# A change to a kernel

A Trainium2 kernel in raw Bass. Each change is traced through the code before it is run; then its result is given, and at the end why.

## The inputs

From the reference program:

~~~python
kernel_name = 'mk_macaron_d1_jaxref_r4_6fc6ba'
~~~

The reference program's inputs, by name, type and shape:

~~~text
L0_attn_x: float32 [16, 512, 256]
L0_attn_q_w1: float32 [256, 256]
L0_attn_q_b1: float32 [256]
L0_attn_q_w2: float32 [256, 256]
L0_attn_q_b2: float32 [256]
L0_attn_k_w1: float32 [256, 256]
L0_attn_k_b1: float32 [256]
L0_attn_k_w2: float32 [256, 256]
L0_attn_k_b2: float32 [256]
L0_attn_v_w: float32 [256, 256]
L0_attn_v_b: float32 [256]
L0_attn_g_w: float32 [256, 256]
L0_attn_g_b: float32 [256]
L0_attn_p_w: float32 [256, 256]
L0_attn_p_b: float32 [256]
L0_ffn_router_weight: float32 [16, 256]
L0_ffn_e_bias: float32 [16]
L0_ffn_gate_w: float32 [16, 128, 256]
L0_ffn_up_w: float32 [16, 128, 256]
L0_ffn_down_w: float32 [16, 256, 128]
L0_ffn_sh_gate_w: float32 [256, 256]
L0_ffn_sh_up_w: float32 [256, 256]
L0_ffn_sh_down_w: float32 [256, 256]
~~~

## The kernel

This version passes the check below. Parts that the changes do not touch are left out, as marked.

~~~python
from collections import Counter
from contextlib import ExitStack
import concourse.bass as bass
from concourse import mybir
ALU = mybir.AluOpType
ACT = mybir.ActivationFunctionType
F32 = mybir.dt.float32
F16 = mybir.dt.float16
I32 = mybir.dt.int32
U32 = mybir.dt.uint32
AX_X = mybir.AxisListType.X
P = 128
SEQS, TOK, D = 16, 512, 256
TT = TOK // P
KT = D // P
HEADS, HD = 16, 16
ATT_SCALE = HD ** -0.5
E, TOPK, GROUPS, TOPG = 16, 4, 4, 2
EG = E // GROUPS
SHARED = 2
NE = E + SHARED
ROUTE_SCALE = 2.5
HALF = 0.5
LN_EPS = 1e-5
J16 = 16
Q32 = TOK // J16
W_SCALE = 64.0
INV_W = 1.0 / W_SCALE
SENTINEL = -1.0e38
MARK = 1.0e38
PADS = 8 - TOPK
SMALL = 16 * 5
ROWS = 16 * 4
K1, Q1, V, G = range(4)
K2, Q2 = range(2)
# ... lines 36 to 43 stand in the diff
RING_W = 8
RING_S = 3
RING_F = 1
OLDER, PER_SEQ = 0.9, 0.01
LATE, FILL, LAST, SUMS = 1.5, 1.2, 1.6, 1.4
OWN_XTF = 2 * SEQS - 1
RING_P = 3
RING_Y = 6
RING_H = 3
GATES, DOWNS, SIDES = 2, 1, 4
SWITCH = 1.3
ROUTE_STEPS = 27
ROUTED_AT, BASE_AT, IDX_AT = 16, 18, 21
DENSE_STEPS = 20
MIX_STEPS = 4
TABLE_STEPS = 35
CONSTS = 30
def stages():
    out, tile = [], 0
    for ffn in range(2):
        left = [r for r in SPARSE if r // SEQS == ffn]
        assert len(left) == sum(CHUNKS[ffn])
        for i, n in enumerate(CHUNKS[ffn]):
            big = n * TOK * TOPK // BIG - E
            small = (n * TOK * TOPK - big * BIG + E * (SLOT - 1)) // SLOT
            assert big >= 0 and big % 2 == 0 and small <= 4 * QUADS
            tiles = big + 2 * QUADS
            region = SLOT + TOK * max(chunks[i] for chunks in CHUNKS if i < len(chunks))
            out.append(dict(routings=left[:n], region=region, buffer=i, big=big, tile=tile, tiles=tiles))
            left, tile = left[n:], tile + tiles
    return out
def unit_tables():
    units = []
    for st in stages():
        n, entry_big, entry_small = st["tiles"] // 2, 0, st["big"]
        for i in range(n):
            quad = (i + 1) * QUADS // n > i * QUADS // n
            units.append((True, entry_small, 4) if quad else (False, entry_big, 2))
            entry_small, entry_big = entry_small + 4 * quad, entry_big + 2 * (not quad)
    return units
def routed_before(r):
    dense = sum(d < r for d in DENSE)
    return ROUTE_STEPS * (r - dense) + DENSE_STEPS * dense
def sparse_before(r):
    return sum(s < r for s in SPARSE)
def scatters_before(r, ring, i):
    return sum(s < r and s % ring == i for s in SPARSE)
class Plan:
    WEIGHT = dict(
        SP=dict(wload=0.5, load=0.5, store=0.5, zero_rows=1.0, xload=2.6, ystore=0.5),
        PE=dict(turn_w=0.5, small=0.4, turnR=0.95, logits=0.75, rank=0.25, turn_tab=0.3, gate=1.36, up=1.36, down=0.89, dense_down=0.89,
                turnA=0.95, proj=2.65, second=3.5, gproj=1.36, kv=1.85, z=0.5, apply=1.85, regroup=0.95, out=4.4),
        ACT=dict(small_hi=0.6, w_hi=0.6, w_copy=0.6, norm=2.1, normA=2.1, xs_hi=1.05, xtf_hi=1.03, xtf_lo=1.03, sigmoid=0.9,
                 silu=0.62, yev=0.62, xta_hi=1.2, gelu=2.0, absolute=1.05, exp=2.1, ln=2.1, gate_gelu=1.9, ot=1.6),
        POOL=dict(rootR=1.7, rootA=1.7, scatter=5.1, gather=5.1),
        DVE=dict(small_lo=0.6, w_lo=0.69, group_p=0.5, stats=1.85, xs_lo=1.25, scores=0.8, groups=1.85, experts=2.3,
                 slots=1.5, weights=2.2, table_cols=7.5, table=0.3, prod=0.7, shared_sum=0.7, combine=3.3,
                 statsA=1.85, xta_lo=1.4, add_bias=1.4, gate_bias=0.7, finish=1.25,
                 dense_weights=1.6, dense_sum=1.1, kv_mask=0.45, mix=3.0, gate_out=1.45, residual=1.4))
    MOVES = dict(wload=0.8, load=1.6, store=1.6, zero_rows=5.5, xload=3.2, ystore=0.85, scatter=1.7, gather=1.7)
    TABLE = dict(sigmoid=("exp", "gelu", "silu"), silu=("silu",), gelu=("gelu",), gate_gelu=("gelu",), exp=("exp",), ln=("ln",))
    RANK = dict(down=0, dense_down=0, silu=0, yev=0, prod=0, rootR=0, rootA=0)
    EARLY = ("stats", "norm", "xs_hi", "xs_lo", "turnR", "xtf_hi", "xtf_lo", "logits", "sigmoid", "scores", "groups",
             "experts", "rank", "slots", "weights")
    MIDDLE = ("gather", "combine", "statsA", "normA", "turnA", "xta_hi", "xta_lo", "proj", "gelu", "second", "add_bias",
              "absolute", "exp", "ln", "finish", "kv", "kv_mask", "z", "mix", "apply", "gate_out", "regroup", "ot", "out",
              "residual", "gproj", "gate_bias", "gate_gelu")
    ROUTING = ("stats", "norm", "xs_hi", "xs_lo", "turnR", "xtf_hi", "xtf_lo", "logits", "sigmoid", "scores", "groups",
               "experts", "rank", "slots", "scatter")
    TAKES = dict(turnA=2, proj=2, second=2, gproj=1, kv=1, z=1, apply=2, regroup=2, out=2, turnR=2, logits=1,
                 rank=1, dense_down=1, turn_w=1, small=1, turn_tab=1)
    GIVES = dict(xta_lo=("turnA", ("xta_lo_done",) * 2, lambda k, b: 2 * k + b + 1),
                 gelu=("proj", ("gelu_done",) * 2, lambda k, b: 2 * k + b + 1),
                 add_bias=("second", ("kq_biased",) * 2, lambda k, b: 2 * k + b + 1),
                 gate_bias=("gproj", ("gate_biased",), lambda k, b: k + 1),
                 kv_mask=("kv", ("kv_masked",), lambda k, b: k + 1),
                 mix=("z", ("mix_step",), lambda k, b: MIX_STEPS * k + 1),
                 gate_out=("apply", ("og_done",) * 2, lambda k, b: TT * k + 2 * b + 2),
                 residual=("out", ("x2_done",) * 2, lambda k, b: 2 * k + b + 1),
                 xtf_lo=("turnR", ("xtf_hi_done", "xtf_lo_done"), lambda k, b: k + 1),
# ... lines 124 to 158 left out
    def home(self, r):
        return ("R1", r) if r < SEQS else ("C1", r - SEQS)
# ... lines 161 to 164 left out
    def stage_of(self, r):
        return next(q for q, st in enumerate(self.stage) if r in st["routings"])
    def stage_of_tile(self, t):
        return next(q for q, st in enumerate(self.stage) if st["tile"] <= t < st["tile"] + st["tiles"])
    def piece(self, name, key, *before):
        p = name, key
        self.begin[p], self.missing[p] = 0.0, 0
        for b in before:
            if b in self.ended:
                self.begin[p] = max(self.begin[p], self.ended[b])
            else:
                self.missing[p] += 1
                self.followers.setdefault(b, []).append(p)
        if not self.missing[p]:
            self.open.append(p)
# ... lines 180 to 186 left out
    def lay_out(self):
        piece = self.piece
        for n in range(self.n_weights):
            pw = n == self.n_weights - 1
            piece("wload", n, *[("next", "wload", n - 1)] * (n > 0), *[("turn_w", n - RING_W)] * (n >= RING_W))
# ... lines 192 to 203 left out
        for r in range(2 * SEQS):
# ... lines 205 to 212 left out
        for n in range(SEQS):
            self.attention_pieces(n)
            self.sum_pieces("C1", n, n)
            self.sum_pieces("C2", n, SEQS + n)
            piece("store", ("C2", n), *self.summed(SEQS + n))
        piece("gate", 0)
    def summed(self, c):
        if c in DENSE:
            return [("dense_sum", (c, E - 1, b)) for b in range(2)]
        return [("combine", (c, 1))]
    def route_pieces(self, r):
        piece, was = self.piece, r > 0
        if r < SEQS:
            piece("load", ("R1", r), *[("next", "load", ("R1", r - 1))] * was)
        piece("stats", r, ("load", ("R1", r)) if r < SEQS else ("residual", r - SEQS), *[("norm", r - 1)] * was)
        piece("rootR", r, ("stats", r))
        piece("norm", r, ("rootR", r), *[("xs_lo", r - 1)] * was)
        piece("xs_hi", r, ("norm", r), *[("scatter", (r - RING_S, TT - 1))] * (r - RING_S in SPARSE),
              *[("turnR", r - RING_S)] * (r >= RING_S))
        piece("xs_lo", r, ("xs_hi", r))
        piece("turnR", r, ("xs_lo", r), *[("turnR", r - 1)] * was,
              *([("gproj", (SEQS - 1, 1))] if r == OWN_XTF else
                [("xtf_read", r - RING_F), ("logits", r - RING_F)] * (r >= RING_F)))
        piece("xtf_hi", r, ("turnR", r))
        piece("xtf_lo", r, ("turnR", r))
        piece("logits", r, ("xtf_hi", r), ("xtf_lo", r), ("small_lo", 0))
        piece("sigmoid", r, ("logits", r), *[("dense_weights" if r - 1 in DENSE else "weights", r - 1)] * was)
        piece("scores", r, ("sigmoid", r))
        piece("groups", r, ("scores", r))
        piece("experts", r, ("groups", r))
        if r in DENSE:
            piece("dense_weights", r, ("experts", r))
            return
        piece("rank", r, ("experts", r))
        q = self.stage_of(r)
        new = q > 0 and r == self.stage[q]["routings"][0]
        piece("slots", r, ("rank", r), *[("table_cols", q - 1)] * new)
        piece("weights", r, ("slots", r))
        for t in range(TT):
            piece("scatter", (r, t), ("slots", r), *[("next", "scatter", (r, t - 1) if t else (SPARSE[sparse_before(r) - 1], TT - 1))] * (was or t > 0))
        piece("store", ("R", r), ("shared_sum", (r, 1)))
    def sum_pieces(self, kind, n, c):
        if c in DENSE:
            return
        st = self.stage[self.stage_of(c)]
        self.piece("load", (kind, n), ("ystore", st["tile"] + st["tiles"] - 1), ("store", ("R", c)),
                   *[("next", "load", (kind, n - 1))] * (n > 0))
        for t in range(TT):
            self.piece("gather", (c, t), ("load", (kind, n)), *[("next", "gather", (c, t - 1))] * (t > 0))
        for b in range(2):
            self.piece("combine", (c, b), ("gather", (c, 2 * b + 1)), *[("combine", (c, 0))] * b)
    def attention_pieces(self, n):
        piece, was = self.piece, n > 0
        piece("statsA", n, ("combine", (n, 1)), *[("normA", n - 1)] * was)
        piece("rootA", n, ("statsA", n))
        piece("normA", n, ("rootA", n), *[("apply", n - 1)] * was)
        piece("turnA", n, ("normA", n), *[("gproj", (n - 1, 1))] * was)
        piece("xta_hi", n, ("turnA", n))
        piece("xta_lo", n, ("xta_hi", n))
        for i in range(3):
            piece("proj", (n, i), *([("proj", (n, i - 1))] if i else [("xta_lo", n), ("w_copy", self.n_weights - 1)]),
                  *[("second", (n - 1, i))] * (was and i < 2))
            piece("gelu", (n, i), ("proj", (n, i)))
        for i in range(2):
            piece("second", (n, i), ("gelu", (n, i)), *[("kv", n - 1)] * was, *[("second", (n, 0))] * i)
            piece("add_bias", (n, i), ("second", (n, i)))
            piece("absolute", (n, i), ("add_bias", (n, i)), *[("out" if i else "regroup", n - 1)] * was, *[("absolute", (n, 0))] * i)
            piece("finish", (n, i), ("ln", n), *[("finish", (n, 0))] * i)
            piece("gproj", (n, i), ("xta_lo", n), *[("gate_out", n - 1)] * was, *[("gproj", (n, 0))] * i)
            piece("gate_bias", (n, i), ("gproj", (n, i)))
        piece("exp", n, ("absolute", (n, 0)), ("absolute", (n, 1)))
        piece("ln", n, ("exp", n))
        piece("gate_gelu", n, ("gate_bias", (n, 0)), ("gate_bias", (n, 1)))
        piece("kv", n, ("finish", (n, 1)))
        piece("kv_mask", n, ("kv", n))
        piece("z", n, ("kv_mask", n))
        piece("mix", n, ("z", n))
        piece("apply", n, ("mix", n), ("gelu", (n, 2)), ("gate_gelu", n), ("finish", (n, 1)))
        piece("gate_out", n, ("apply", n))
        piece("regroup", n, ("gate_out", n))
        for b in range(2):
            piece("ot", (n, b), ("regroup", n), *[("ot", (n, 0))] * b)
        piece("out", n, ("ot", (n, 1)))
        piece("residual", n, ("out", n))
    def xload_piece(self, p):
        q = self.stage_of_tile(2 * p)
        last = self.stage[q]["routings"][-1]
        self.piece("xload", p, ("table", q), ("scatter", (last, TT - 1)), ("zero_rows", self.stage[q]["buffer"]),
                   *[("next", "xload", p - 1)] * (p > 0))
    def unit_pieces(self, g, unit):
        piece, kind, i = self.piece, *unit[:2]
        freed = self.h_freed_by.get(g - RING_H)
        piece("silu", g, ("gate", g), *[freed] * (g >= RING_H))
        piece("up", g, ("gate", g), *[("prod", g - 1)] * (g > 0))
        piece("prod", g, ("up", g), ("silu", g))
        piece("gate", g + 1, ("up", g), *[("silu", g + 1 - GATES)] * (g + 1 >= GATES))
        if unit[0] == "shared" and unit[2] == 0:
            self.h_freed_by[g] = "down", (g + 1, 1)
            return
        self.h_freed_by[g] = ("dense_down", (i, unit[2], 1)) if kind == "dense" else ("down", (g, 1))
        for b in range(2):
            if kind == "dense":
                e = unit[2]
                piece("dense_down", (i, e, b), ("prod", g), *[("dense_down", (i, e, 0))] * b)
                piece("dense_sum", (i, e, b), ("dense_down", (i, e, b)),
                      ("dense_sum", (i, e - 1, b)) if e else ("shared_sum", (i, b)))
                continue
            before = self.evicts[-DOWNS:][:1] if len(self.evicts) >= DOWNS else []
            self.y_free[g, b] = before[0] if before else None
            piece("down", (g, b), ("prod", g), *before, *[("down", (g, 0))] * b)
            if kind == "pair":
                t = 2 * i + b
                piece("yev", t, ("down", (g, b)), *[("ystore", t - RING_Y)] * (t >= RING_Y), *[("next", "yev", t - 1)] * (t > 0))
                piece("ystore", t, ("yev", t), *[("next", "ystore", t - 1)] * (t > 0))
                self.evicts.append(("yev", t))
            else:
                piece("shared_sum", (i, b), ("down", (g, b)))
                self.evicts.append(("shared_sum", (i, b)))
    def unit_for(self, at):
        if self.units and self.units[-1][0] == "shared" and self.units[-1][2] == 0:
            return at, ("shared", self.units[-1][1], 1)
        best = None
        r, p = self.next_shared, self.next_pair
        if r < 2 * SEQS and ("xtf_lo", r) in self.ended and ("xtf_hi", r) in self.ended and ("w_copy", 2) in self.ended:
            best = max(at, self.ended["xtf_lo", r], self.ended["xtf_hi", r], self.ended["w_copy", 2]), ("shared", r, 0)
        if p < self.pairs and ("xload", p) in self.ended and ("w_copy", self.n_ffn - 1) in self.ended:
            start = max(at, self.ended["xload", p], self.ended["w_copy", self.n_ffn - 1])
            if best is None or start < best[0]:
                best = start, ("pair", p)
        d, e = self.next_dense
        if d < len(DENSE) and self.next_shared > DENSE[d] and ("dense_weights", DENSE[d]) in self.ended:
            start = max(at, self.ended["dense_weights", DENSE[d]])
            if best is None or start < best[0]:
                best = start, ("dense", DENSE[d], e)
        return best
    def rank(self, p):
        name, key = p
        if name == "gate" or name == "up":
            unit = self.unit_now[key] if name == "gate" else self.units[key]
            return LATE if unit[0] == "shared" else FILL if unit[0] == "pair" else LAST
        n = key[0] if isinstance(key, tuple) else key
        if name in self.MIDDLE:
            return SUMS if n >= SEQS else OLDER + PER_SEQ * n
        if name in self.ROUTING and n >= SEQS:
            return OLDER + PER_SEQ * (n - SEQS)
        if name in self.EARLY and key < SEQS:
            return LATE
        return self.RANK.get(name, 1)
    def could_begin(self, p):
        name, key = p
        at = max(self.free[self.engine[name]], self.begin[p])
        if name in self.TABLE and self.table not in self.TABLE[name]:
            at += SWITCH
        if name in self.TAKES:
            n = self.TAKES[name]
            if len(self.idle) < n:
                return None
            return max([at] + [i[3] for i in self.idle[:n]])
        if name == "load":
            spare = 1 if key[0] == "R1" or ("load", ("R1", SEQS - 1)) in self.ended else 2
            return max(at, self.rooms[0][1]) if len(self.rooms) >= spare else None
        if name == "gather" and key[1] % 2 == 0:
            return max(at, self.halves[0][2]) if self.halves else None
        if name == "gate":
            best = self.unit_for(at)
            if best is None:
                return None
            at, self.unit_now[key] = best
        return at
    def put_in_order(self):
        while self.open:
            best = None
            for p in self.open:
                at = self.could_begin(p)
                if at is not None and (best is None or (at, self.rank(p)) < best[:2]):
                    best = at, self.rank(p), p
            if best is None:
                assert self.open == [("gate", len(self.units))], self.open
# ... lines 391 to 395 left out
        assert not any(self.missing.values()) and len(self.units) == self.pairs + 4 * SEQS + E * len(DENSE)
    def put(self, p, at):
# ... lines 398 to 406 left out
        if name in ("gate", "up"):
            unit = self.unit_now[key] if name == "gate" else self.units[key]
# ... lines 409 to 429 left out
        if name == "store":
            kind, n = key
            stay = self.home(n) if kind == "R" else key if SEQS + n in SPARSE else self.home(SEQS + n)
# ... lines 433 to 439 left out
        if name == "gate":
# ... lines 441 to 452 left out
        self.happened(("next", *p), end)
# ... lines 454 to 459 left out
def macaron(nc, x, q_w1, q_b1, q_w2, q_b2, k_w1, k_b1, k_w2, k_b2, v_w, v_b, g_w, g_b, p_w, p_b,
            router_w, e_bias, gate_w, up_w, down_w, sh_gate_w, sh_up_w, sh_down_w, out):
    ctx = ExitStack()
    with ctx:
# ... lines 464 to 498 left out
        before = sb("before", [P, GROUPS, GROUPS])
        after = sb("after", [P, GROUPS, GROUPS])
# ... lines 501 to 546 left out
        idx = sb("idx", [P, SEQS, TT, TOPK], U32)
        comb = sb("comb", [P, SEQS, TT, TOPK])
        dense_comb = sb("dense_comb", [P, len(DENSE), TT, E])
# ... lines 550 to 572 left out
        h = sb("h", [P, RING_H, TOK])
# ... lines 574 to 576 left out
        gate = sb("gate", [P, TT, D])
# ... lines 578 to 601 left out
        xr = nc.dram_tensor("xr", [2 * SEQS, TOK, D], F32)
# ... lines 603 to 649 left out
        silu_done = sem("silu_done")
        prod_done = sem("prod_done")
# ... lines 652 to 726 left out
        def side_is_free(pe, taker, key, b=0):
            _, freed, n, _ = plan.banks[taker, key][b]
            if freed is not None:
                pe.wait_ge(counts[freed], n)
        def stay_of(r):
            return plan.stays[plan.home(r)]
        def stay_of_sum(c):
            return stay_of(c) if c in DENSE else plan.stays["C1", c] if c < SEQS else plan.stays["C2", c - SEQS]
# ... lines 735 to 740 left out
        def combined(engine, c):
            if c in DENSE:
# ... lines 743 to 759 left out
        def xtf_read(r):
            return plan.units.index(("dense", r, E - 1)) + 1 if r in DENSE else shared_over(r)
        def xtf_of(r):
            return xta if r == OWN_XTF else xtf[:, r % RING_F]
        def xtf_is_free(act, r):
            if r == OWN_XTF:
                act.wait_ge(gproj_done, 2 * SEQS)
# ... lines 767 to 779 left out
        def _(sp):
# ... lines 781 to 794 left out
            def load(key):
# ... lines 796 to 801 left out
                else:
                    r = n if kind == "C1" else SEQS + n
# ... lines 804 to 806 left out
            def store(key):
# ... lines 808 to 811 left out
                else:
                    stay, dst = stay_of_sum(SEQS + n), oview[n]
                    combined(sp, SEQS + n)
# ... lines 815 to 856 left out
        def _(pe):
# ... lines 858 to 975 left out
            def down(key):
# ... lines 977 to 986 left out
                for j in range(2):
                    dst = down_ps[nth("down", key) % DOWNS][:, j * D:(j + 1) * D]
                    if kind == "pair":
# ... lines 990 to 992 left out
                        last = pe.matmul(dst, h[:, g % RING_H, c], w, start=True, stop=True)
                    else:
                        c = slice((2 * b + j) * P, (2 * b + j + 1) * P)
                        for s in range(SHARED):
                            last = pe.matmul(dst, h[:, (g - 1 + s) % RING_H, c], dn[:, E + s, :],
                                             start=(s == 0), stop=(s == SHARED - 1))
                last.then_inc(down_done, 1)
            def dense_down(key):
# ... lines 1001 to 1004 left out
                for j in range(2):
                    c = slice((2 * b + j) * P, (2 * b + j + 1) * P)
                    last = pe.matmul(side("dense_down", key)[:, j * D:(j + 1) * D], h[:, g % RING_H, c], dn[:, e, :],
# ... lines 1008 to 1103 left out
            plan.walk(dict(turn_w=turn_w, small=small, turnR=turnR, logits=logits, rank=rank, turn_tab=turn_tab,
                           gate=gate_, up=up, down=down, dense_down=dense_down, turnA=turnA, proj=proj, second=second_, gproj=gproj,
                           kv=kv_, z=z, apply=apply, regroup=regroup, out=out_))
        @block.scalar
        def _(act):
# ... lines 1109 to 1137 left out
            def normA(n):
                if n:
                    act.wait_ge(apply_done, 2 * n)
                normalise(0, n, stay_of(SEQS + n), xna).then_inc(xna_done, 1)
# ... lines 1142 to 1161 left out
            def silu(g):
                act.wait_ge(gate_done, g + 1)
                if g >= RING_H:
                    name, key = plan.h_freed_by[g - RING_H]
                    act.wait_ge(dense_downed if name == "dense_down" else down_done, nth(name, key) + 1)
                act.activation(h[:, g % RING_H], gate_ps[g % GATES][:], ACT.Silu, scale=INV_W).then_inc(silu_done, 1)
# ... lines 1168 to 1204 left out
            def gate_gelu(n):
                for b in range(2):
                    act.wait_ge(gate_biased, 2 * n + b + 1)
                    act.activation(gate[:, 2 * b:2 * b + 2], gate[:, 2 * b:2 * b + 2], ACT.Gelu).then_inc(gate_ready, 1)
# ... lines 1209 to 1215 left out
            plan.walk(dict(small_hi=small_hi, w_hi=w_hi, w_copy=w_copy, norm=norm, normA=normA, xs_hi=xs_hi, xtf_hi=xtf_hi,
                           xtf_lo=xtf_lo, sigmoid=sigmoid, silu=silu, yev=yev, xta_hi=xta_hi, gelu=gelu,
                           absolute=absolute, exp=exp, ln=ln, gate_gelu=gate_gelu, ot=ot_))
        @block.gpsimd
        def _(pool):
# ... lines 1221 to 1279 left out
            def scatter(key):
# ... lines 1281 to 1286 left out
                for k in range(TOPK):
                    pool.indirect_dma_start(
                        out=xd[buffer_of[q]][:, :], out_offset=bass.IndirectOffsetOnAxis(ap=idx[:, r % SEQS, t, k:k + 1], axis=0),
                        in_=xs[:, r % RING_S, t].rearrange("p h d -> p (h d)"), in_offset=None).then_inc(scattered[r % RING_S], 16)
            def gather(key):
# ... lines 1292 to 1299 left out
                for j in range(TOPK):
                    pool.indirect_dma_start(
                        out=yg[:, half, t % 2, j].bitcast(U32), out_offset=None, in_=yd[buffer_of[q]][:, :],
                        in_offset=bass.IndirectOffsetOnAxis(ap=idx[:, c % SEQS, t, j:j + 1], axis=0)
# ... lines 1304 to 1306 left out
        def _(dve):
# ... lines 1308 to 1341 left out
            def stats(r):
                if r < SEQS:
                    stay_loaded(dve, stay_of(r))
                else:
                    dve.wait_ge(x2_done, 2 * (r - SEQS) + 2)
# ... lines 1347 to 1349 left out
            def statsA(n):
# ... lines 1351 to 1353 left out
                moments(0, n, stay_of(SEQS + n))
# ... lines 1355 to 1406 left out
            def slots_(r):
# ... lines 1408 to 1420 left out
                route_link(r, IDX_AT, dve.tensor_scalar(idx[:, r % SEQS], slot8[:, :, 0:TOPK], -1.0, None, ALU.add))
            def weights_(r):
# ... lines 1423 to 1430 left out
                route_link(r, 27, dve.scalar_tensor_tensor(
                    out=comb[:, r % SEQS], in0=weight[:], scalar=ROUTE_SCALE * HALF * INV_W,
                    in1=wrec[:].unsqueeze(2).broadcast_to([P, TT, TOPK]), op0=ALU.mult, op1=ALU.mult))
            def dense_weights(r):
# ... lines 1435 to 1439 left out
                route_link(r, DENSE_STEPS, dve.scalar_tensor_tensor(
                    out=dense_comb[:, DENSE.index(r)], in0=slots[:], scalar=ROUTE_SCALE * HALF * INV_W,
# ... lines 1442 to 1501 left out
            def prod(g):
                dve.wait_ge(up_done, g + 1)
                dve.wait_ge(silu_done, g + 1)
                dve.scalar_tensor_tensor(out=h[:, g % RING_H], in0=up_ps[:], scalar=INV_W, in1=h[:, g % RING_H],
# ... lines 1506 to 1514 left out
            def dense_sum(key):
# ... lines 1516 to 1521 left out
                for j in range(2):
                    t = 2 * b + j
                    part = rows(stay_of(r))[:, t, :]
                    dve.scalar_tensor_tensor(out=part, in0=side("dense_down", key)[:, j * D:(j + 1) * D],
                                             scalar=dense_comb[:, DENSE.index(r), t, e:e + 1], in1=part,
                                             op0=ALU.mult, op1=ALU.add).then_inc(dense_done, 1)
            def combine(key):
# ... lines 1529 to 1534 left out
                for j in range(TOPK):
                    for par in range(2):
# ... lines 1537 to 1540 left out
                        dve.scalar_tensor_tensor(out=part, in0=yg[:, half, par, j], scalar=comb[:, c % SEQS, t, j:j + 1], in1=part,
# ... lines 1542 to 1555 left out
            def gate_bias(key):
# ... lines 1557 to 1560 left out
                unscale(side("gproj", key), gate[:, 2 * b:2 * b + 2], 0, gate_biased)
# ... lines 1562 to 1583 left out
            def gate_out(n):
                dve.wait_ge(gate_ready, 2 * n + 2)
                dve.wait_ge(kq_summed, 2 * n + 2)
                for t in range(TT):
                    dve.wait_ge(apply_done, 2 * n + t // 2 + 1)
                    dve.tensor_tensor(og[:, :, :, t, :].rearrange("p a h n -> p h a n"),
                                      by_head(side("apply", n, t // 2)[:, (t % 2) * D:(t % 2 + 1) * D]), by_head(gate[:, t, :]),
                                      ALU.mult).then_inc(og_done, 1)
            def residual(n):
                combined(dve, n)
                for h in range(2):
                    dve.wait_ge(project_done, 2 * n + h + 1)
                    part = flat(rows(stay_of(SEQS + n))[:, 2 * h:2 * h + 2])
# ... lines 1597 to 1606 left out
def kernel(**inputs):
# ... lines 1608 to 1617 left out
    args.append(nc.dram_tensor("out_dram", (SEQS, TOK, D), F32, kind="ExternalOutput").ap())
# ... lines 1619 to 1621 left out
~~~

## The check

Each version is built for the chip and then run in the instruction-level simulator with its race detector on. The run must end, and the outputs must be finite and agree with the reference within bounds. A version can fail by a data race, a semaphore race, a deadlock, NaN or inf, wrong values, a read of memory that it has not written, or a refusal by the build. The simulator fills memory that was never written with NaN and refuses most reads of bytes that still belong to an earlier tile. The race detector takes semaphore waits and drains, with what follows from them, as order. Queue order serves between TensorE's matmuls and transposes, except in the row-tile case below; on another engine it does not order a compute instruction's write after an earlier compute instruction's read, whatever the distance. It also counts as data races, when nothing orders them, two engines on one PSUM bank and 32-partition quadrant, reads included; two matmuls from different row tiles of one tiling mode into one bank and quadrant; and two Pool instructions in which different Q7 cores both read or both write the same 16 partitions, the cores being counted from each operand's start partition. A wait on an engine's compute instruction covers its earlier compute instructions. Most reads of SBUF or PSUM bytes last written under another tensor's name are refused, padding included.

## Change 1, to the kernel above

~~~diff
--- before.py
+++ after.py
@@ -36,8 +36,8 @@
 SLOT, BIG = 128, 256
 QUADS = 12
 ROW = 2 * D
-CHUNKS = ((4, 6, 6), (5, 5, 4))
-DENSE = (2 * SEQS - 2, 2 * SEQS - 1)
+CHUNKS = ((4, 6, 6), (6, 5, 4))
+DENSE = (2 * SEQS - 1,)
 SPARSE = tuple(r for r in range(2 * SEQS) if r not in DENSE)
 NC = max(len(chunks) for chunks in CHUNKS)
 RING_X = 4
~~~

### Trace

1. Diff inventory, one hunk.
 - `CHUNKS` second row goes from (5, 5, 4) to (6, 5, 4). It touches `stages()`, `unit_tables()`, the DRAM buffers indexed by `buffer`, tile and pair counts, and the `ystore` and `xload` numbering.
 - `DENSE` goes from (30, 31) to (31,). It touches `SPARSE`, the shape and index of `dense_comb`, `idx`/`comb` slot 14, `xs` slot 0, the stay of C2 14, `xr[30]`, the `xtf` ring, and the counts from `routed_before` and `sparse_before`.

2. Do the build asserts hold? `SPARSE` has 31 entries: 16 with r // 16 == 0, and 16..30, which is 15. Row sums are 4+6+6 = 16 and 6+5+4 = 15. The new n = 6: 6·512·4 = 12288; big = 12288 // 256 − 16 = 32, even; small = (12288 − 8192 + 16·127) // 128 = 6128 // 128 = 47, within 4·12 = 48. For n = 5, big = 24 and small = 47; for n = 4, big = 16 and small = 47. `assert big >= 0 and big % 2 == 0 and small <= 4 * QUADS` holds.

3. Tiles per stage become 40, 56, 56 and 56, 48, 40: 296 in all against 288, or 148 pairs. Stage 3 has 28 units, of which 12 are quads and 16 are pairs: 16·2 = 32 big entries and 12·4 = 48 small entries, exactly `big` and `4 * QUADS`. Per-stage sizes equal those already used by stages 1 and 2, so no single-stage table outgrows an existing one.

4. Does buffer 0 still fit? `region=SLOT + TOK * max(...)` takes the max over both rows: max(4, 6) gives 128 + 3072 = 3200, against 2688. An expert receives at most 512 rows per routing, 3072 for six, plus 128. Buffers 1 and 2 already have 3200. The allocation of `xd` and `yd` is left out, as is the extent of `zero_rows`. Stage 0 and stage 3 both get the same region from the max, so their layouts agree, as with 4 and 5.

5. Can stage 3 scatter into buffer 0 while stage 0 reads it? Routing 16 needs residual(0), after `combine (0, 1)`, whose gather follows a load that waits for `ystore` of stage 0's last tile. All stage 0 loads of x precede that.

6. `dense_comb = sb("dense_comb", [P, len(DENSE), TT, E])` is [128, 1, 4, 16], 256 bytes smaller. The writer uses `DENSE.index(r)` = 0 for r = 31, and `dense_sum` reads index 0. No index 1 remains in the printed lines.

7. Routing 30 now runs rank, slots, weights and scatter. `idx[:, 30 % 16]` is slot 14, last read by gathers of c = 14. Is that overwrite ordered? stats(30) waits `x2_done` ≥ 2·14 + 2 = 30; residual(14) follows combine(14), which consumes those gathers. The same chain, through ACT and PE, separates `comb` slot 14's reads from weights(30).

8. `xs` slot 30 % 3 = 0 was last scattered by r = 27, in `SPARSE`, so the plan orders xs_hi(30) after scatter (27, 3). Routing 31 uses slot 1, last scattered by 28. `scatters_before` counts membership in `SPARSE`, not a literal.

9. `route_link` counts: r = 30 starts at 27·30 = 810 and r = 31 at 27·31 = 837, with 20 dense steps. `sigmoid` 31 has `weights` 30 as predecessor, chosen by `r - 1 in DENSE`.

10. `xtf`: `OWN_XTF` is 31, still the dense one, using `xta` after `gproj_done` ≥ 32. r = 30 uses ring slot 0, and `xtf_read(30)` becomes `shared_over(30)`; no later routing takes that slot.

11. Sequence 14's output now uses `plan.stays["C2", 14]`: store of R 30 to `xr` (32 rows), then load C2 14 after that store and the last `ystore`, then two combines and the final store. `stay_of_sum(30)` picks C2 14 by the same membership test as `summed` and the plan's `store` branch. Could the rooms lock? Room C1 14 is now released after store R 30, as for 16..29; only home(31) is kept. After all R1 loads a C1 or C2 load needs two spare rooms or one by the `spare` line, and fewer rooms are held at the tail than before. The body of `put` for rooms is left out.

12. Unit count: 148 pairs + 64 shared + 16 dense. `h_freed_by` still names the releasing instruction for each unit, and `silu` chooses its semaphore from that name.

13. No fault follows from the printed lines. The riskiest new access is the slots_(30) write of `idx` slot 14, closed by `dve.wait_ge(x2_done, 2 * (r - SEQS) + 2)`. Residual doubt rests on omitted sizes and waits. The forecast is a pass.

Verdict before the run: it passes the check (chance of passing: 79 in 100).

### Result

The version failed with a data race.

~~~text
RaceCondition: Single-core race (core 0)
WRITE(h) without proper synchronization with prior op READ(h) which is PE instruction #10179, but this WRITE is only synchronized with PE instructions through #10178.
Prior Instruction I-35476 :  PE Matmult out=[dt.float32@bank3_set:[[512, 128], [1, 256]]] in=[dt.float32@dn_set:R[PE_tmp_35474][[4608, 128], [1, 256]], dt.float32@h_set+768:[[1536, 128], [1, 128]]] start_tensor_calc=True stop_tensor_calc=True tile_size=(128, 128) tile_position=(0, 0) 
Current Instruction I-49923 : DVE TensorScalarPtr wait:S[silu_done]>=206 out=[dt.float32@h_set+512:[[1536, 128], [1, 512]]] in=[dt.float32@bank2_set:[[512, 128], [1, 512]], 0.015625, dt.float32@h_set+512:[[1536, 128], [1, 512]]] op0=AluOpType.mult reverse0=False op1=AluOpType.mult reverse1=False apply_transpose=False is_tensor_scalar_addr=False is_scalar_tensor_tensor=True is_tensor_tensor_scan=False negate_second_output=False  update:S[prod_done]++1
~~~

## Trying a fix

The DVE write at `h_set+512` is slot 1; `silu_done` >= 206 makes it `prod(205)`. PE #10179 reads `h_set+768`, the same slot, for bank 3 with a register-chosen expert: the second half of a pair's `down`, so unit 202. `silu(205)` waits for that `down`, but `prod(205)` merely counts 206 increments. The plan gives `silu` only `gate` and its own `freed` as predecessors, never `silu` g - 1. After a pair 202 and a dense 203, `down (202, 1)` can lag behind `dense_down`. Then `silu(206)` is placed before `silu(205)` and supplies increment 206; #10178 is likely that `dense_down`'s last matmul. The new `CHUNKS` and `DENSE` shifted the plan into this inversion. The repair must keep `silu` in unit order. Doing so in the plan, as `yev` does, also protects any left-out count in `gate_`.

~~~diff
--- before.py
+++ after.py
@@ -303,5 +303,5 @@
         piece, kind, i = self.piece, *unit[:2]
         freed = self.h_freed_by.get(g - RING_H)
-        piece("silu", g, ("gate", g), *[freed] * (g >= RING_H))
+        piece("silu", g, ("gate", g), *[freed] * (g >= RING_H), *[("next", "silu", g - 1)] * (g > 0))
         piece("up", g, ("gate", g), *[("prod", g - 1)] * (g > 0))
         piece("prod", g, ("up", g), ("silu", g))
~~~

With `silu` in unit order, increment g + 1 comes from `silu(g)`, whose wait on `h_freed_by` covers the last read of the slot, and `prod(g)` inherits it. An earlier `silu` needs nothing from a later one, so no cycle arises. The added edge can move later pieces of the plan, and another count that relied on an accidental order may show. The other printed counts mostly follow ordered predecessors, so a pass is likely. Chance of passing: 85 in 100.

The patched version passed the check.

The pass confirms that the unordered `silu` was the fault. That unit 203 was dense was not shown, and the patched version was not run on a chip. The patch cures it, giving up a `silu`'s freedom to overtake an earlier one and nothing of the change. "The repair must keep `silu` in unit order" is too strong: `prod` could instead wait for `nth("silu", g) + 1`, by the code's own idiom; untried.

## Why change 1 failed

A bare count such as `dve.wait_ge(silu_done, g + 1)` names its producer only if ACT issues the silus in unit order. `piece("gate", g + 1, ...)` keeps only silu(g + 1 - GATES) ahead, so a neighbour can overtake. The same lines stand in the kernel that passes; likely only its plan's order protected them.

On a chip `prod` may multiply old `h` contents or overwrite them under the matmul. The Trainium skill's overview says that engines synchronise only through semaphores, so harm is possible (not run).

The trace in hindsight. Step 12 stopped short. It tested the release side, "`silu` chooses its semaphore from that name", and stopped. It never asked what `dve.wait_ge(silu_done, g + 1)` counts, so it assumed that the silu issued at place g + 1 is silu(g).

The printed plan shows otherwise: `yev` carries `("next", "yev", t - 1)`, and `silu` had no such edge until the patched version. Making routing 30 sparse and resizing a stage can swap neighbouring silus, since `put_in_order` picks the earliest start and breaks ties by `rank`. The hazard was visible from that, though which pair swaps needs the plan to be run.

Step 13's "No fault follows from the printed lines" was false, since the bare count and the missing edge are both printed. It chose `idx` slot 14 as the riskiest access, although the changed unit mix bore most on the `h` ring. Step 11's "fewer rooms are held at the tail" was not established, and it misread the `spare` line: once the last R1 load has ended, a C1 or C2 load needs one spare room; it needs two only before that. The arithmetic in steps 2, 3, 7 and 9 holds.

To carry over. When a change reshuffles a greedily planned kernel, check for each wait of the form `sem >= index + 1` that plan edges force its producer to issue in index order, or take the count from the producer's place in the plan, as `nth` does, especially where producers are released by different instructions.
